# A change to a kernel

A Trainium2 kernel in raw Bass. Each change is traced through the code before it is run; then its result is given, and at the end why.

## The inputs

From the reference program:

~~~python
kernel_name = 'mk_gnn_resnorm_d4_gnn_r8_6d6cba'
~~~

The reference program's inputs, by name, type and shape:

~~~text
x: float32 [6250, 128]
src: int32 [106250]
dst: int32 [106250]
edge_attr_16: float32 [106250, 16]
edge_attr_4: float32 [106250, 4]
edge_attr_64: float32 [106250, 64]
node_vec1: float32 [6250, 1]
L0_gnn_Wl0: float32 [128, 256]
L0_gnn_bl0: float32 [256]
L0_gnn_Wr0: float32 [128, 256]
L0_gnn_g0: float32 [256]
L0_gnn_b0: float32 [256]
L0_gnn_Wl1: float32 [256, 256]
L0_gnn_bl1: float32 [256]
L0_gnn_Wr1: float32 [256, 256]
L0_gnn_g1: float32 [256]
L0_gnn_b1: float32 [256]
L0_gnn_Wp: float32 [256, 128]
L0_gnn_bp: float32 [128]
L2_gnn_W_sc0: float32 [32, 32]
L2_gnn_W_sc1: float32 [32, 32]
L2_gnn_W_l1_0: float32 [32, 32]
L2_gnn_W_l1_1: float32 [32, 32]
L2_gnn_W_fc1: float32 [64, 64]
L2_gnn_W_fc2: float32 [64, 128]
L2_gnn_W_l2_A0: float32 [32, 32]
L2_gnn_W_l2_B0: float32 [32, 32]
L2_gnn_W_l2_C1: float32 [32, 32]
L2_gnn_W_l2_D1: float32 [32, 32]
L2_gnn_W_l3_A: float32 [32, 1]
L2_gnn_W_l3_B: float32 [32, 1]
L3_gnn_W_ep: float32 [16, 16]
L3_gnn_b_ep: float32 [16]
L3_gnn_W_lin: float32 [128, 128]
L3_gnn_W_edge: float32 [16, 128]
L3_gnn_att_src: float32 [4, 32]
L3_gnn_att_dst: float32 [4, 32]
L3_gnn_att_edge: float32 [4, 32]
L3_gnn_bias: float32 [128]
L3_gnn_ln_g: float32 [128]
L3_gnn_ln_b: float32 [128]
~~~

## The kernel

This version passes the check below. Parts that the changes do not touch are left out, as marked.

~~~python
from contextlib import ExitStack
import numpy as np
import concourse.bass as bass
from concourse import mybir
F32 = mybir.dt.float32
I32 = mybir.dt.int32
BF16 = mybir.dt.bfloat16
ALU = mybir.AluOpType
ACT = mybir.ActivationFunctionType
AX_X = mybir.AxisListType.X
P = 128
N = 6250
# ... lines 13 to 17 left out
U = 8
# ... lines 19 to 30 left out
HID = 256
CH = 448
# ... lines 33 to 36 left out
G = 7
# ... lines 38 to 62 left out
    def __init__(self, eng, sem, base=0, took=None):
        self.eng, self.sem, self.base, self.n, self.took = eng, sem, base, 0, took
# ... lines 65 to 74 left out
def build(nc, a, out):
# ... lines 76 to 78 left out
    with ctx:
# ... lines 80 to 94 left out
        s = {
            "srcS": sb("srcS", [P, EROWS], I32),
            "dstS": sb("dstS", [P, EROWS]),
            "iota": sb("iota", [P, P]),
# ... lines 99 to 123 left out
        setup(nc, a, t, s)
        sage(nc, a, t, s)
        moebius(nc, a, t, s)
        equivariant(nc, a, t, s)
        gat(nc, a, t, s, out)
    return nc
def eights(eng, work):
    with eng.Fori(0, BODIES // 4) as i:
        for h in range(4):
            work(4 * i + h, 2 * i + h // 2, h)
    for h in range(BODIES % 4):
        work(BODIES // 4 * 4 + h, BODIES // 4 * 2 + h // 2, h)
def fours(eng, work):
    for h in range(BUFS):
        work(h, 0, h)
    with eng.Fori(1, BODIES // BUFS) as i:
        for h in range(BUFS):
            work(BUFS * i + h, i, h)
    for k in range(BODIES // BUFS * BUFS, BODIES):
        work(k, k // BUFS, k % BUFS)
def broadcast(ap, shape, axis):
    return ap.unsqueeze(axis).broadcast_to(shape)
def node_tiles(eng, s, i4):
# ... lines 147 to 155 stand in the diff
        def sb(name, shape, dt=F32):
            return ctx.enter_context(nc.sbuf_tensor(name, shape, dt))
        sem = Semaphores(nc, ctx, "su_")
        first_i = sb("first_i", [P, EROWS], I32)
        edge_i = sb("edge_i", [P, 2, 7, P], I32)
        edge_f = sb("edge_f", [P, 2, 7, P])
        col_i = sb("col_i", [P, EROWS], I32)
        col_f = sb("col_f", [P, EROWS])
        node_i = sb("node_i", [P, TILES], I32)
        iota_i = sb("iota_i", [P, P], I32)
        part_i = sb("part_i", [P, 1], I32)
        part_f = s["part"]
        part8_i = sb("part8_i", [P, 1], I32)
        part8 = sb("part8", [P, 1])
        row_i = sb("row_i", [P, 7], I32)
        row_f = sb("row_f", [P, 7])
        part128 = sb("part128", [P, 1])
        junk = sb("junk", [P, EROWS])
        cnt = sb("cnt", [P, 1])
        bound = sb("bound", [P, 1])
        reach = sb("reach", [P, EROWS], BF16)
        stT = sb("stT", [P, EROWS])
# ... lines 178 to 181 left out
        ps = ctx.enter_context(nc.psum_tensor("su_ps", [P, 8, 512], F32))
# ... lines 183 to 193 left out
        def _(pool):
            pool.iota(part_i[:], pattern=[[0, 1]], base=0, channel_multiplier=1).then_inc(iotas, 1)
            pool.iota(col_i[:], pattern=[[1, EROWS]], base=0, channel_multiplier=0).then_inc(iotas, 1)
            pool.iota(iota_i[:], pattern=[[1, P]], base=0, channel_multiplier=0).then_inc(iotas, 1)
            pool.iota(row_i[:], pattern=[[P, 7]], base=0, channel_multiplier=1).then_inc(iotas, 1)
            pool.iota(node_i[:], pattern=[[P, TILES]], base=0, channel_multiplier=1).then_inc(iotas, 1)
        @block.tensor
        def _(pe):
            pe.wait_ge(reach_ready, 1)
            for h in range(2):
                last = pe.matmul(ps[:, h, 0:2 * QUART], s["ones_h"][0:TILES, :], reach[0:TILES, h * 2 * QUART:(h + 1) * 2 * QUART],
                                 start=True, stop=True)
            last.then_inc(counted, 1)
            for q in range(4):
                pe.wait_ge(pick_ready, q + 1)
                for n in range(2):
                    for j, c in enumerate(chunks[q]):
                        last = pe.matmul(ps[:, 2 + q, 256 * n:256 * n + QUART], edge_f[:, n, c], pick[q][:, j], start=(j == 0),
                                         stop=(j == len(chunks[q]) - 1))
                last.then_inc(picked, 1)
        @block.vector
        def _(dve):
# ... lines 216 to 239 left out
            for q in range(4):
                for j, c in enumerate(chunks[q]):
                    do.put(dve.tensor_scalar(pick[q][:, j], stE[:, q * QUART:(q + 1) * QUART], row_f[:, c:c + 1], None, ALU.is_equal))
                do.sync()
                dve.sem_inc(pick_ready, 1)
            four = stT[0:1].rearrange("o (n f) -> o n f", f=4)
            do.put(dve.tensor_copy(s["iota"][:], iota_i[:]))
            do.put(dve.tensor_scalar(part8_i[:], part_i[:], 4, None, ALU.logical_shift_right))
            do(dve.tensor_copy(pack[:, 1], four[:, :, 3]))
            do.put(dve.tensor_copy(part8[:], part8_i[:]))
            for f in (2, 1, 0):
                do(dve.scalar_tensor_tensor(pack[:, f % 2], pack[:, (f + 1) % 2], 64.0, four[:, :, f], ALU.mult, ALU.add))
            do.put(dve.tensor_copy(s["stepT"][:], pack[:, 0]))
            do.put(dve.tensor_scalar(s["tri"][:], s["iota"][:], part_f[:], None, ALU.is_gt))
            do.put(dve.tensor_scalar(s["tri_f"][:], s["iota"][:], part_f[:], None, ALU.is_gt))
            do.put(dve.tensor_scalar(s["eighth"][:], s["iota"][:, 0:8], part8[:], None, ALU.is_equal))
            do.put(dve.tensor_scalar(s["ident"][:], s["iota"][:], part_f[:], None, ALU.is_equal))
            do.put(dve.tensor_copy(s["sval"][:, :, 0], node_i[:]))
            def steps(q):
# ... lines 259 to 261 left out
                do.put(dve.scalar_tensor_tensor(s["dstS"][:, cols], stT[:, cols], -float(P), ps[:, 2 + q, 256:256 + QUART],
# ... lines 263 to 266 left out
class LayerNorm:
    def __init__(self, ctx, nc, new_sem, name):
        sb = lambda n, shape: ctx.enter_context(nc.sbuf_tensor(f"{name}_ln_{n}", shape, F32))
        sem = lambda n: new_sem(f"ln_{n}")
# ... lines 271 to 283 left out
    def group(self, dve, g, v, out, sumsq=False):
        per_group = 3 * G + 1 + G * sumsq
        do = Chain(dve, self.own, g * per_group)
        rows = [v[:, bass.ds(g * G + u, 1)].rearrange("p o d -> p (o d)") for u in range(G)]
# ... lines 288 to 312 left out
def side_weights(sp, a, w1d, w2d, w_in):
    for h in range(2):
        half = slice(64 * h, 64 * h + 64)
        sp.dma_start(w1d[half, half], a["L2_gnn_W_fc1"]).then_inc(w_in, 16)
        for n, column in enumerate((2, 0, 1, 3)):
            sp.dma_start(w2d[half, P * h + 32 * n:P * h + 32 * n + 32],
                         a["L2_gnn_W_fc2"][:, 32 * column:32 * column + 32]).then_inc(w_in, 16)
def sage_first(nc, a, t, s):
    PRE = 4
    with ExitStack() as ctx:
        def sb(name, shape, dt=F32):
            return ctx.enter_context(nc.sbuf_tensor(f"s0_{name}", shape, dt))
        sem = Semaphores(nc, ctx, "s0_")
        ps = ctx.enter_context(nc.psum_tensor("s0_ps", [P, 8, 512], F32))
        agg = sb("agg", [P, TILES, P + 1])
        rows = sb("rows", [P, SLOTS, D])
        onehot = sb("onehot", [P, U, P])
# ... lines 330 to 342 left out
        wep = sb("wep", [P, 8, 16])
        bep = sb("bep", [P, 1])
        wedge = sb("wedge", [P, D])
        atte = sb("atte", [P, D])
        wa1 = sb("wa1", [P, 4])
        wa = sb("wa", [P, 8, 4])
        ystage = sb("ystage", [P, G, 3, HID], BF16)
        yrest = sb("yrest", [P, 3, HID])
        setup_in, w_in, edge_w_in = sem("setup_in"), sem("w_in"), sem("edge_w_in")
        w1d_zero, agg_zero, wa_own, wa_ready = sem("w1d_zero"), sem("agg_zero"), sem("wa_own"), sem("wa_ready")
        gathered = [sem(f"gathered{u}_") for u in range(SLOTS)]
        onehot_ready, step_done, added = sem("onehot_ready"), sem("step_done"), sem("added")
        es_in = [sem(f"es_in{b}_") for b in range(BUFS)]
        ea_in = [sem(f"ea_in{b}_") for b in range(BUFS)]
        w_out = [sem(f"w_out{b}_") for b in range(BUFS)]
        erow_out = [sem(f"erow_out{b}_") for b in range(BUFS)]
        e4_ready = sem("e4_ready")
        h_psum, h_ready, w_psum, w_ready = sem("h_psum"), sem("h_ready"), sem("w_psum"), sem("w_ready")
        eh_psum, eh_ready, ae_psum, erow_ready = sem("eh_psum"), sem("eh_ready"), sem("ae_psum"), sem("erow_ready")
        pre_psum, pre_ready = sem("pre_psum"), sem("pre_ready")
        rc_own, rc_ready, rc_out = sem("rc_own"), sem("rc_ready"), sem("rc_out")
        dense_ready, summed, hi_ready, rest_ready, mid_ready, staged = (
            sem("dense_ready"), sem("summed"), sem("hi_ready"), sem("rest_ready"), sem("mid_ready"), sem("staged"))
        stored = [sem(f"stored{u}_") for u in range(G)]
        h0_out = sem("h0_out")
        block = ctx.enter_context(nc.Block())
        N_SETUP = 16 * 4
        @block.sync
        def _(sp):
            for b in range(AHEAD):
                sp.dma_start(es[:, b], a["side64"][:, b * SIDE:(b + 1) * SIDE]).then_inc(es_in[b], 16)
            for tile, name in ((wep1, "W_ep"), (bep, "b_ep"), (wedge, "W_edge")):
                sp.dma_start(tile[:], a["eight_" + name]).then_inc(edge_w_in, 16)
            sp.dma_start(atte[:], a["L3_gnn_att_edge"].rearrange("h c -> (h c)").partition_broadcast(P)).then_inc(edge_w_in, 16)
            for b in range(AHEAD):
                sp.dma_start(ea[:, b], a["side16"][:, b * SIDE16:(b + 1) * SIDE16]).then_inc(ea_in[b], 16)
            sp.wait_ge(w1d_zero, 2)
            side_weights(sp, a, w1d, w2d, w_in)
            sp.dma_start(wl[:], a["L0_gnn_Wl0"]).then_inc(setup_in, 16)
            sp.dma_start(wr[:], a["L0_gnn_Wr0"]).then_inc(setup_in, 16)
            sp.dma_start(bl[:], a["L0_gnn_bl0"].rearrange("(o n) -> o n", o=1)).then_inc(setup_in, 16)
            sp.dma_start(xT[:], a["xT"]).then_inc(setup_in, 16)
            sp.wait_ge(rc_ready, 1)
            sp.dma_start(t["rc"].rearrange("(t p o) -> p t o", p=P, o=1), rc[:].unsqueeze(2),
                         allow_slow_non_contiguous=True).then_inc(rc_out, 16)
            h_rows = t["h0"].rearrange("(g u p) f -> g p u f", p=P, u=G)
            for n in range(TILES):
                sp.wait_ge(staged, n + 1)
                sp.dma_start(t["ys"][n * P:(n + 1) * P, :],
                             ystage[:, n % G].rearrange("p s d -> p (s d)")).then_inc(stored[n % G], 16)
# ... lines 393 to 406 left out
        def _(pool):
            for n in range(STEPS):
                if n % 4 == 0 and n >= SLOTS:
                    pool.wait_ge(step_done, n + 4 + CREDIT - SLOTS)
                pool.indirect_dma_start(rows[:, n % SLOTS, :], None, a["x"],
                                        bass.IndirectOffsetOnAxis(ap=s["srcS"][:, n:n + 1], axis=0)).then_inc(gathered[n % SLOTS], 16)
# ... lines 413 to 450 left out
        def _(pe):
# ... lines 452 to 454 left out
            def steps(k, lo, hi):
                for u in range(lo, hi):
# ... lines 457 to 459 left out
                    if u % 4 == 0:
                        pe.wait_ge(onehot_ready, 2 * k + u // 4 + 1)
                    pe.wait_ge(added, n + 1)
                    pe.matmul(ps[:, u % 4, P:P + 1], onehot[:, u], s["ones"][:, 0:1], start=True, stop=True)
                    pe.matmul(ps[:, u % 4, 0:P], rows[:, slot], onehot[:, u], start=True, stop=True).then_inc(step_done, 1)
            for k in range(BODIES):
# ... lines 466 to 476 left out
                pe.wait_ge(h_ready, k + 2)
                pe.wait_ge(w_ready, k + 1)
                for n in range(2):
                    last = pe.matmul(ps[:, 7, 2 * n * P:(2 * n + 2) * P], hT[:, n * P:(n + 1) * P], w2d[:],
                                     start=True, stop=True)
                last.then_inc(w_psum, 1)
                if PRE <= k < PRE + TILES:
                    if k == PRE:
                        pe.wait_ge(setup_in, N_SETUP)
                    n = k - PRE
                    pe.matmul(ps[:, 5, HID:2 * HID], xT[:, n * P:(n + 1) * P], wr[:], start=True, stop=False)
                    pe.matmul(ps[:, 5, HID:2 * HID], s["ones"][0:1, :], bl[:], start=False, stop=True).then_inc(pre_psum, 1)
                steps(k, 4, 6)
                pe.wait_ge(eh_ready, k + 2)
                pe.wait_ge(erow_ready, k + 1)
                pe.matmul(ps[:, 6, 0:32], eh[:], wa[:].rearrange("p n f -> p (n f)"), start=True,
                          stop=True).then_inc(ae_psum, 1)
                steps(k, 6, 8)
            pe.wait_ge(added, STEPS + 4)
            for n in range(TILES):
                if n >= 4:
                    pe.wait_ge(summed, n - 3)
                pe.matmul(ps[:, n % 4, 0:HID], agg[:, n, 0:P], wl[:], start=True, stop=True).then_inc(dense_ready, 1)
        @block.vector
        def _(dve):
            dve.memset(w1d[:], 0.0).then_inc(w1d_zero, 1)
            dve.memset(w2d[:], 0.0).then_inc(w1d_zero, 1)
            dve.memset(agg[:], 0.0).then_inc(agg_zero, 1)
            dve.sem_inc(h_ready, 1)
            dve.sem_inc(w_ready, 1)
            dve.sem_inc(eh_ready, 1)
            dve.sem_inc(erow_ready, 1)
            dve.sem_inc(added, 4)
            def compare(b):
                dve.wait_ge(step_done, max(4 * b + 4 + CREDIT - U, 0))
                one_hot(dve, s, onehot, b, b % 2).then_inc(onehot_ready, 1)
            compare(0)
            compare(1)
            dve.wait_ge(edge_w_in, 16 * 4)
            do = Chain(dve, wa_own)
            do(dve.tensor_tensor(wedge[:], wedge[:], atte[:], ALU.mult))
            do(dve.tensor_reduce(wa1[:], wedge[:].rearrange("p (h c) -> p h c", h=4), AX_X, ALU.add))
            do(dve.tensor_tensor(wep[:], broadcast(wep1[:], [P, 8, 16], 1), broadcast(s["eighth"][:], [P, 8, 16], 2), ALU.mult))
            dve.tensor_tensor(wa[:], broadcast(wa1[:], [P, 8, 4], 1), broadcast(s["eighth"][:], [P, 8, 4], 2),
                              ALU.mult).then_inc(wa_ready, 1)
            dve.wait_ge(agg_zero, 1)
            def one_hots(b, half):
                dve.wait_ge(step_done, 4 * b + 4 + CREDIT - U)
                one_hot(dve, s, onehot, b, half).then_inc(onehot_ready, 1)
            def add(k, u, tile):
                dve.wait_ge(step_done, U * k + u + 1 + CREDIT)
                dve.wait_ge(added, U * k + u + 4)
                into = agg[:, bass.ds(tile, 1), :].rearrange("p o n -> p (o n)")
                dve.tensor_tensor(into, into, ps[:, u % 4, 0:P + 1], ALU.add).then_inc(added, 1)
            def body(k, i, h, whole):
                later = not isinstance(i, int) or i > 0
                for u in range(U):
                    b = 2 * k + u // 4
                    if u % 4 == 0:
                        tiles = node_tiles(dve, s, b)
                        if u or not isinstance(k, int) or k:
                            if whole or u == 0:
                                one_hots(b + 1, (u // 4 + 1) % 2)
                    add(k, u, tiles[u % 4])
                    if u == 1:
                        dve.wait_ge(eh_psum, k + 1)
                        dve.tensor_scalar(eh[:], ps[:, 4, 0:P], bep[:, 0:1], 0.0, ALU.add, ALU.max).then_inc(eh_ready, 1)
                        dve.wait_ge(es_in[h], 16 * i + 16)
                        if later:
                            dve.wait_ge(w_out[h], 16 * i)
                        dve.tensor_copy(wrow[:, h, :, D:WW],
                                        es[:, h, 2 * P:SIDE].rearrange("p (n f) -> p n f", n=WB)).then_inc(e4_ready, 1)
                dve.wait_ge(ae_psum, k + 1)
                if later:
# ... lines 551 to 577 left out
def sage_second(nc, a, t, s):
    PAIRS = -(-TILES // 2)
    QUADS4 = -(-TILES // 4)
    with ExitStack() as ctx:
        def sb(name, shape, dt=F32):
            return ctx.enter_context(nc.sbuf_tensor(f"s1_{name}", shape, dt))
        sem = Semaphores(nc, ctx, "s1_")
        ps = ctx.enter_context(nc.psum_tensor("s1_ps", [P, 8, 512], F32))
# ... lines 586 to 589 left out
        onehot = sb("onehot", [P, U, P], BF16)
# ... lines 591 to 605 left out
        bias = onehot[:, 0:2].rearrange("p u n -> p (u n)").bitcast(F32)
# ... lines 607 to 620 left out
        tot, start = (spare[:, 3 * CH + n * P:3 * CH + (n + 1) * P] for n in (4, 5))
        rank = sb("rank", [P, TILES])
        setup_in, w_in, w1d_zero = sem("setup_in"), sem("w_in"), sem("w1d_zero")
        gathered = [sem(f"gathered{u}_") for u in range(SLOTS)]
        onehot_ready, step_done, added, agg_zero = sem("onehot_ready"), sem("step_done"), sem("added"), sem("agg_zero")
        es_in = [sem(f"es_in{b}_") for b in range(BUFS)]
        w_out = [sem(f"w_out{b}_") for b in range(BUFS)]
        e4_ready = sem("e4_ready")
        h_psum, h_ready, w_psum, w_ready = sem("h_psum"), sem("h_ready"), sem("w_psum"), sem("w_ready")
        hin_in = [sem(f"hin_in{u}_") for u in range(4)]
        own = sem("own")
        turned, yT_ready = sem("turned"), sem("yT_ready")
        var_ready, std_ready, bn_ready, const_psum, w_scaled = (sem("var_ready"), sem("std_ready"), sem("bn_ready"),
                                                                sem("const_psum"), sem("w_scaled"))
        sign_ready, pre_psum, pre_ready = sem("sign_ready"), sem("pre_psum"), sem("pre_ready")
        cum_ready, hist_ready, place_in, place_ready, place_free = (sem("cum_ready"), sem("hist_ready"), sem("place_in"),
                                                                    sem("place_ready"), sem("place_free"))
        rank_ready, sorted_out, sorted_in = sem("rank_ready"), sem("sorted_out"), sem("sorted_in")
        deg_ready, dmax_ready, plan_ready, span_in = sem("deg_ready"), sem("dmax_ready"), sem("plan_ready"), sem("span_in")
        mean_ready, dense_ready, sum_ready, relu_ready = (sem("mean_ready"), sem("dense_ready"), sem("sum_ready"),
                                                          sem("relu_ready"))
        wps_ready, bias_psum, bias_ready, projected, staged = (sem("wps_ready"), sem("bias_psum"), sem("bias_ready"),
                                                               sem("projected"), sem("staged"))
        x_in = [sem(f"x_in{u}_") for u in range(G)]
        x1_out = sem("x1_out")
        block = ctx.enter_context(nc.Block())
        N_SETUP = 16 * 10
        chunk = lambda c: slice(c * CH, (c + 1) * CH)
        half = lambda f: slice(f * P, (f + 1) * P)
        TURN = 2
        HIST = TURN + QUADS4 + 2
        CONST = TURN + PAIRS + 4
        OWN = CONST + 3
        PLACE = OWN + 1
        PLACED = PLACE + 2 * QUADS4 + 1
        @block.sync
        def _(sp):
            sp.sem_inc(ln.free, 1)
            for b in range(AHEAD):
                n = BODIES + b
                sp.dma_start(es[:, b], a["side64"][:, n * SIDE:(n + 1) * SIDE]).then_inc(es_in[b], 16)
            sp.wait_ge(w1d_zero, 2)
            side_weights(sp, a, w1d, w2d, w_in)
            def load_h(n):
                sp.dma_start(hin[:, n % 4], t["h0"][n * P:(n + 1) * P, :]).then_inc(hin_in[n % 4], 16)
            for n in range(4):
                load_h(n)
            sp.dma_start(wl[:], a["L0_gnn_Wl1"].rearrange("(k p) n -> p k n", p=P)).then_inc(setup_in, 16)
            sp.dma_start(wr[:], a["L0_gnn_Wr1"].rearrange("(k p) n -> p k n", p=P)).then_inc(setup_in, 16)
            for n, name in enumerate(("bl1", "g1", "b1", "g0", "b0")):
# ... lines 671 to 687 left out
            with sp.Fori(0, GROUPS) as g:
                sp.wait_ge(ln.ready, g + 1)
                sp.dma_start(rows_out[bass.ds(g, 1)].rearrange("o p u f -> (o p) u f"), x1).then_inc(x1_out, 16)
# ... lines 691 to 696 left out
        def _(pool):
            for n in range(STEPS):
                if n % 4 == 0 and n >= SLOTS:
                    pool.wait_ge(step_done, n + 4 + CREDIT - SLOTS)
                pool.indirect_dma_start(rows[:, n % SLOTS, :], None, t["ys"],
                                        bass.IndirectOffsetOnAxis(ap=s["srcS"][:, n:n + 1], axis=0)).then_inc(gathered[n % SLOTS], 16)
            pool.wait_ge(rank_ready, 1)
            for n in range(TILES):
                pool.indirect_dma_start(t["srt"][:, :], bass.IndirectOffsetOnAxis(ap=s["rank"][:, n:n + 1], axis=0),
                                        s["sval"][:, n, :], None).then_inc(sorted_out, 16)
            pool.wait_ge(deg_ready, 1)
            pool.partition_all_reduce(dmax[:], s["sdeg"][:], P, bass.bass_isa.ReduceOp.max).then_inc(dmax_ready, 1)
# ... lines 709 to 756 left out
        def _(pe):
            pe.sem_inc(step_done, CREDIT)
            pe.wait_ge(w_in, 160)
            def steps(k, lo, hi):
                for u in range(lo, hi):
# ... lines 762 to 764 left out
                    if u % 4 == 0:
                        pe.wait_ge(onehot_ready, 2 * k + u // 4 + 1)
                    pe.wait_ge(added, n + 1)
                    for f in range(2):
                        for part in range(3):
                            at = part * HID + f * P
                            last = pe.matmul(ps[:, u % 4, half(f)], rows[:, slot, at:at + P], onehot[:, u],
                                             start=(part == 0), stop=(part == 2))
                    last.then_inc(step_done, 1)
            def turn_pair(j):
                pe.wait_ge(yT_ready, j)
                for m in range(2):
                    n = 2 * j + m
                    if n < TILES:
                        pe.wait_ge(hin_in[n % 4], 16 * (n // 4) + 16)
                        for f in range(2):
                            last = pe.transpose(ps[:, 6, 256 * f + P * m:256 * f + P * m + P], hin[:, n % 4, half(f)], s["ident"][:])
                last.then_inc(turned, 1)
            def own_part(j):
# ... lines 784 to 787 left out
                for k in range(2):
                    pe.matmul(ps[:, 6, 0:CH], wr[:, k, half(f)], yT[:, k, chunk(c)], start=(k == 0), stop=False)
                pe.matmul(ps[:, 6, 0:CH], bwl[:, half(f)], sign[:, c % 2], start=False, stop=True).then_inc(pre_psum, 1)
            for k in range(BODIES):
# ... lines 792 to 798 left out
                for n in range(2):
                    last = pe.matmul(ps[:, 7, 2 * n * P:(2 * n + 2) * P], hT[:, n * P:(n + 1) * P], w2d[:],
                                     start=True, stop=True)
                last.then_inc(w_psum, 1)
# ... lines 803 to 809 left out
                if k == CONST:
                    pe.wait_ge(bn_ready, 1)
                    pe.wait_ge(yT_ready, PAIRS)
                    for f in range(2):
                        for m in range(2):
                            pe.matmul(ps[:, 6, f:f + 1], wr[:, m, half(f)], shift[:, m:m + 1], start=(m == 0), stop=(m == 1))
                    for m in range(2):
                        last = pe.matmul(ps[0:1, 6, 256:256 + HID], shift[:, m:m + 1], wl[:, m], start=(m == 0), stop=(m == 1))
                    last.then_inc(const_psum, 1)
# ... lines 819 to 822 left out
                if k >= PLACE and (k - PLACE) % 2 == 0 and (k - PLACE) // 2 < QUADS4:
# ... lines 824 to 826 left out
                    for m in range(many):
                        place = ps[:, 4, m * P:(m + 1) * P]
                        pe.matmul(place, s["ones_h"][:], cum[:, m], start=True, stop=False)
                        last = pe.matmul(place, s["tri"][:], oh[:, m], start=False, stop=True)
                    last.then_inc(place_ready, 1)
                steps(k, 4, 8)
            pe.wait_ge(pre_ready, 2 * NCH + 1)
            for n in range(2 * NCH):
                c, f = n // 2, n % 2
                if f == 0:
                    pe.wait_ge(mean_ready, c + 1)
                if n >= 4:
                    pe.wait_ge(sum_ready, n - 3)
                for k in range(2):
                    last = pe.matmul(ps[:, n % 4, 0:CH], wl[:, k, half(f)], agg[:, k, chunk(c)], start=(k == 0), stop=(k == 1))
                last.then_inc(dense_ready, 1)
            pe.wait_ge(wps_ready, 1)
            for k in range(2):
                last = pe.matmul(ps[0:1, 7, 0:D], shift[:, k:k + 1], wp[:, k], start=(k == 0), stop=(k == 1))
            last.then_inc(bias_psum, 1)
            pe.wait_ge(bias_ready, 1)
            pe.matmul(ps[:, 7, D:2 * D], s["ones"][0:1, :], bp[:], start=True, stop=True).then_inc(bias_psum, 1)
            for n in range(TILES):
                if n >= G:
                    pe.wait_ge(staged, n - G + 1)
                for f in range(2):
                    last = pe.matmul(ps[:, n % G, 0:D], yT[:, f, n * P:(n + 1) * P], wps[:, f], start=(f == 0), stop=(f == 1))
                last.then_inc(projected, 1)
        @block.vector
        def _(dve):
            do = Chain(dve, own)
            dve.memset(w1d[:], 0.0).then_inc(w1d_zero, 1)
            dve.memset(w2d[:], 0.0).then_inc(w1d_zero, 1)
            dve.memset(agg[:], 0.0).then_inc(agg_zero, 1)
            dve.sem_inc(h_ready, 1)
            dve.sem_inc(w_ready, 1)
            dve.sem_inc(added, 4)
            def one_hots(b):
                if b >= 2:
                    dve.wait_ge(step_done, 4 * b + 4 + CREDIT - U)
                one_hot(dve, s, onehot, b, b % 2).then_inc(onehot_ready, 1)
            def add(n, tile):
                dve.wait_ge(step_done, n + 1 + CREDIT)
                dve.wait_ge(added, n + 4)
                into = agg[:, :, bass.ds(tile * P, P)]
                dve.tensor_tensor(into, into, ps[:, n % 4, 0:HID].rearrange("p (k n) -> p k n", n=P), ALU.add).then_inc(added, 1)
            def key_hot(b):
                many = min(4, TILES - 4 * b)
                wide = [P, many, P]
                do(dve.tensor_tensor(oh[:, 0:many], broadcast(s["iota"][:], wide, 1),
                                     broadcast(key[:, 4 * b:4 * b + many], wide, 2), ALU.is_equal))
                return many
            def normalise(k):
                do(dve.reciprocal(scale[:], scale[:]))
                do(dve.tensor_tensor(scale[:], scale[:], vecs[:, k], ALU.mult))
                do(dve.tensor_tensor(shift[:], mv[:, :, 0], scale[:], ALU.mult))
                do(dve.tensor_tensor(shift[:], vecs[:, k + 1], shift[:], ALU.subtract))
            def side(k):
                if k == 0:
                    do.put(dve.memset(s["base"][:], 0.0))
                    do.put(dve.memset(s["plan_q"][:], 0.0))
                    do.put(dve.memset(cum[:, 0], 0.0))
                    do(dve.tensor_scalar(key[:], s["deg"][:], float(P - 1), -1.0, ALU.min, ALU.mult))
                    do(dve.tensor_scalar(key[:], key[:], float(P - 1), None, ALU.add))
                    do(dve.tensor_tensor_scan(cumdeg[:], s["ones"][:, 0:TILES], s["deg"][:], 0.0, ALU.mult, ALU.add))
                    do(dve.tensor_tensor(cumdeg[:], cumdeg[:], s["deg"][:], ALU.subtract))
# ... lines 893 to 943 left out
                if k > PLACE and (k - PLACE) % 2 == 1 and b < QUADS4:
                    many = min(4, TILES - 4 * b)
                    dve.wait_ge(place_ready, b + 1)
                    do(dve.tensor_tensor(junk[:, 0:many * P].rearrange("p (t k) -> p t k", k=P),
                                         ps[:, 4, 0:many * P].rearrange("p (t k) -> p t k", k=P), broadcast(start, [P, many, P], 1), ALU.add))
# ... lines 949 to 974 left out
            def mean(c):
                dve.tensor_tensor(agg[:, :, chunk(c)], agg[:, :, chunk(c)], broadcast(rcb[:, chunk(c)], [P, 2, CH], 1),
# ... lines 977 to 1067 left out
def span_sources(pool, a, s, n):
    return pool.indirect_dma_start(s["span_src"][:, n, 0:SPAN], None, a["src"].rearrange("(e o) -> e o", o=1),
                                   bass.IndirectOffsetOnAxis(ap=s["span_at"][:, 0, n:n + 1], axis=0))
def span_scores(pool, t, s, into, n):
    return pool.indirect_dma_start(into, None, t["edge"].rearrange("(e o) -> e o", o=1),
                                   bass.IndirectOffsetOnAxis(ap=s["span_at"][:, 1, n:n + 1], axis=0))
# ... lines 1074 to 1082 left out
def moebius(nc, a, t, s):
    EPS = 1e-7
    TURN_OPS = 4 * NG + 37
    with ExitStack() as ctx:
        def sb(name, shape, dt=F32):
            return ctx.enter_context(nc.sbuf_tensor(f"mb_{name}", shape, dt))
        sem = Semaphores(nc, ctx, "mb_")
# ... lines 1090 to 1139 left out
        def _(pool):
            pool.sem_inc(src_ready, 1)
            for n in range(TILES):
                pool.indirect_dma_start(xd[:, n, :], None, t["x1"],
                                        bass.IndirectOffsetOnAxis(ap=s["perm"][:, n:n + 1], axis=0)).then_inc(nodes_in, 16)
            with pool.Fori(0, span_count(pool, s)) as c:
                for p, lo, hi in phases(turn_counts(pool, s)):
                    with pool.Fori(lo, hi) as b:
                        for r in range(2):
                            pool.wait_ge(idx_ready[r], b + 1)
                            pool.sem_inc(took, 1)
                            for g in range(p + 1):
                                pool.wait_ge(consumed[r][g], b + 1)
                                pool.sem_inc(took, 1)
                                for n in range(PART[g].start, PART[g].stop):
                                    pool.indirect_dma_start(rows[:, r, n, :], None, t["x1"],
                                                            bass.IndirectOffsetOnAxis(ap=idx[:, r, n:n + 1], axis=0)
# ... lines 1157 to 1164 left out
            for n in range(TILES):
                if n % G == 0:
                    pool.wait_ge(ln.ready, n // G + 1)
                pool.indirect_dma_start(t["x2"][:, :], bass.IndirectOffsetOnAxis(ap=s["perm"][:, n:n + 1], axis=0),
# ... lines 1169 to 1171 left out
        def _(act):
            with act.Fori(0, span_count(act, s)) as c:
# ... lines 1174 to 1178 left out
                for p, lo, hi in phases(turns):
                    with act.Fori(lo, hi) as b:
                        for r in range(2):
# ... lines 1182 to 1184 left out
                            act.copy(idx[:, r, 0:UPTO[p]],
                                     s["span_src"][:, 0:UPTO[p], bass.ds(2 * b + (2 + r), 1)].rearrange("p t o -> p (t o)")
# ... lines 1187 to 1201 left out
        def _(dve):
# ... lines 1203 to 1207 left out
            def turn(do, before, p, b, r):
                T = UPTO[p]
# ... lines 1210 to 1228 left out
                do.put(dve.tensor_scalar(valid, s["span_deg"][:, 0:T], s["iota"][:, bass.ds(2 * b + r, 1)], None, ALU.is_gt))
# ... lines 1230 to 1345 left out
            ln.vector(dve, fold, lambda g, u: fold[:, bass.ds(g * G + u, 1)].rearrange("p o d -> p (o d)"))
def load_weights(eng, t, wrow, q, r, first):
    e = eng.snap(4 * q - first).with_bounds(min_val=0, max_val=WTILES - 4)
    return eng.dma_start(wrow[:, r].rearrange("p n f -> p (n f)"), t["w"][:, bass.ds(e * WW, 4 * WW)])
def equivariant(nc, a, t, s):
    MC = 320
    with ExitStack() as ctx:
        def sb(name, shape, dt=F32):
            return ctx.enter_context(nc.sbuf_tensor(f"eq_{name}", shape, dt))
        sem = Semaphores(nc, ctx, "eq_")
        ps = ctx.enter_context(nc.psum_tensor("eq_ps", [P, 8, 512], F32))
# ... lines 1357 to 1364 left out
        fscale = sb("fscale", [P, TILES])
        frow = sb("frow", [P, SLOTS, D])
        wrow = sb("wrow", [P, 4, 4, WW])
        pb = sb("pb", [P, 2, 4, 4, 2, 32])
        msg = sb("msg", [P, 2, 4, MC])
        onehot = sb("onehot", [P, U, P])
        m2 = sb("m2", [P, 3, D + 1])
        rowscale = sb("rowscale", [P, 1])
        mt = sb("mt", [P, 2, 3, P])
        ang = sb("ang", [P, TILES])
        r_ = [sb(f"r{n}", [P, TILES]) for n in range(4)]
        ln = LayerNorm(ctx, nc, sem, "eq")
        xout = sb("xout", [P, G, D])
        x_in, w_zero, w_in = sem("x_in"), sem("w_zero"), sem("w_in")
        own = sem("own")
        xt_psum, xt_ready, f_psum, f_ready = sem("xt_psum"), sem("xt_ready"), sem("f_psum"), sem("f_ready")
        f_out = [sem(f"f_out{n}") for n in range(4)]
        f_all = sem("f_all")
        step_done, onehot_ready = sem("step_done"), sem("onehot_ready")
        gathered = [sem(f"gathered{u}") for u in range(SLOTS)]
        w_row_in = [sem(f"w_row_in{r}") for r in range(4)]
        pb_ready, msg_ready, added = sem("pb_ready"), sem("msg_ready"), sem("added")
        mt_psum, mt_ready, c_psum, c_ready = sem("mt_psum"), sem("mt_ready"), sem("c_psum"), sem("c_ready")
        trig, trig_back = sem("trig"), sem("trig_back")
        stored, sp_took = sem("stored"), sem("sp_took")
        block = ctx.enter_context(nc.Block())
        @block.sync
        def _(sp):
            sp.sem_inc(ln.free, 1)
            sp.dma_start(x2[:], t["x2"].rearrange("(t p) d -> p t d", p=P)).then_inc(x_in, 16)
            sp.dma_start(attr[:].unsqueeze(2), a["attr"].rearrange("(t p) o -> p t o", p=P),
                         allow_slow_non_contiguous=True).then_inc(x_in, 16)
            sp.wait_ge(w_zero, 2)
            sp.dma_start(m1[0:32, 0:32], a["L2_gnn_W_l1_0"]).then_inc(w_in, 16)
            sp.dma_start(m1[0:32, P:P + 32], a["L2_gnn_W_sc0"]).then_inc(w_in, 16)
            for d in range(3):
                sp.dma_start(m1[32 + d:P:3, 32 + 32 * d:64 + 32 * d], a["L2_gnn_W_l1_1"]).then_inc(w_in, 16)
                sp.dma_start(m1[32 + d:P:3, P + 32 + d:2 * P:3], a["L2_gnn_W_sc1"],
                             allow_slow_non_contiguous=True).then_inc(w_in, 16)
            sp.dma_start(m2[0:32, 0, 0:32], a["L2_gnn_W_l2_A0"]).then_inc(w_in, 16)
            sp.dma_start(m2[0:32, 0, D:D + 1], a["L2_gnn_W_l3_A"]).then_inc(w_in, 16)
            for d in range(3):
                at = 32 + 32 * d
                sp.dma_start(m2[at:at + 32, 0, 0:32], a["L2_gnn_W_l2_B0"]).then_inc(w_in, 16)
                sp.dma_start(m2[at:at + 32, 0, D:D + 1], a["L2_gnn_W_l3_B"]).then_inc(w_in, 16)
                sp.dma_start(m2[at - 32:at, 1, 32 + d:D:3], a["L2_gnn_W_l2_C1"],
                             allow_slow_non_contiguous=True).then_inc(w_in, 16)
                n, at = ((1, 96), (2, 0), (2, 32))[d]
                sp.dma_start(m2[at:at + 32, n, 32 + d:D:3], a["L2_gnn_W_l2_D1"],
                             allow_slow_non_contiguous=True).then_inc(w_in, 16)
# ... lines 1415 to 1421 left out
            with sp.Fori(0, GROUPS) as g:
                sp.wait_ge(ln.ready, g + 1)
                sp.dma_start(rows_out[bass.ds(g, 1)].rearrange("o p u f -> (o p) u f"), xout[:]).then_inc(stored, 16)
# ... lines 1425 to 1427 left out
        def _(pool):
            pool.wait_ge(f_all, 1)
            for n in range(STEPS):
# ... lines 1431 to 1433 left out
                pool.indirect_dma_start(frow[:, n % SLOTS, :], None, t["f"],
                                        bass.IndirectOffsetOnAxis(ap=s["srcS"][:, n:n + 1], axis=0)).then_inc(gathered[n % SLOTS], 16)
        @block.scalar
        def _(act):
# ... lines 1438 to 1442 left out
            with act.Fori(0, QUADS // 4) as i:
                for r in range(4):
# ... lines 1445 to 1447 left out
                    for u in range(4):
                        at = act.snap(u + tiles[0] - tiles[u]).with_bounds(min_val=0, max_val=u) if u else 0
                        for f in range(4):
                            lo = 0 if f == 0 else 64
                            last = act.activation(pb[:, r % 2, u, f].rearrange("p c w -> p (c w)"),
                                                  wrow[:, r, bass.ds(at, 1), lo:lo + 64].rearrange("p o f -> p (o f)"),
                                                  ACT.Copy, scale=wrow[:, r, bass.ds(at, 1), D + f])
                    last.then_inc(pb_ready, 1)
# ... lines 1456 to 1465 left out
        def _(pe):
# ... lines 1467 to 1481 left out
            with pe.Fori(0, QUADS // 2) as i:
                for r in range(2):
                    q = 2 * i + r
                    pe.wait_ge(onehot_ready, q + 1)
                    pe.wait_ge(msg_ready, q + 3)
                    for u in range(4):
                        pe.wait_ge(added, 4 * q + u + 1)
                        pe.matmul(ps[:, 4 * r + u, 0:MC], onehot[:, 4 * r + u], msg[:, r, u], start=True,
                                  stop=True).then_inc(step_done, 1)
            def second(n):
                pe.wait_ge(mt_ready, n + 1)
                if n >= 2:
                    pe.wait_ge(c_ready, n - 1)
                for k in range(3):
                    rows = 64 if k == 2 else P
                    last = pe.matmul(ps[:, 6 + n % 2, 0:D + 1], mt[0:rows, n % 2, k], m2[0:rows, k], start=(k == 0), stop=(k == 2))
                last.then_inc(c_psum, 1)
            pe.wait_ge(added, STEPS + 8)
            for n in range(TILES):
                if n >= 2:
                    pe.wait_ge(mt_ready, n - 1)
                for k in range(3):
                    cols = 64 if k == 2 else P
                    last = pe.transpose(ps[0:cols, 4 + n % 2, k * P:(k + 1) * P], acc[:, n, k * P:k * P + cols], s["ident"][:])
                last.then_inc(mt_psum, 1)
                if n:
                    second(n - 1)
            second(TILES - 1)
        @block.vector
        def _(dve):
            do = Chain(dve, own)
            dve.memset(m1[:], 0.0).then_inc(w_zero, 1)
            dve.memset(m2[:], 0.0).then_inc(w_zero, 1)
            dve.sem_inc(added, 8)
            dve.sem_inc(msg_ready, 2)
            do.put(dve.memset(acc[:], 0.0))
            do.put(dve.memset(mt[:], 0.0))
            do(dve.tensor_scalar(rowscale[:], s["part"][:], 32.0, 1.0 / 3.0 ** 0.5 - 1.0, ALU.is_ge, ALU.mult))
            do(dve.tensor_scalar(rowscale[:], rowscale[:], 1.0, None, ALU.add))
            dve.wait_ge(x_in, 32)
            dve.wait_ge(w_in, 16 * 22)
            do(dve.tensor_scalar(fscale[:], attr[:], 1.0 / 32.0 ** 0.5, None, ALU.mult))
            do(dve.tensor_scalar(m2[:, 0], m2[:, 0], rowscale[:], None, ALU.mult))
            def features(n):
                dve.wait_ge(f_psum, n + 1)
                if n >= 4:
                    dve.wait_ge(f_out[n % 4], 16 * (n // 4))
                do.put(dve.tensor_copy(sc[:, n], ps[:, 2 + n % 2, P:2 * P]))
                dve.tensor_scalar(fst[:, n % 4], ps[:, 2 + n % 2, 0:P], fscale[:, n:n + 1], None, ALU.mult).then_inc(f_ready, 1)
            for n in range(TILES):
                dve.wait_ge(xt_psum, n + 1)
                if n >= 2:
                    dve.wait_ge(f_psum, n - 1)
                dve.tensor_copy(xt[:, n % 2], ps[:, n % 2, 0:P]).then_inc(xt_ready, 1)
                if n:
                    features(n - 1)
            features(TILES - 1)
            def one_hots(q, r):
                dve.wait_ge(step_done, 4 * q + 4)
                one_hot(dve, s, onehot, q, r % 2).then_inc(onehot_ready, 1)
            def message(part, q, i, r):
                if part == 0:
                    dve.wait_ge(step_done, 4 * q + 4)
                    dve.wait_ge(pb_ready, q + 5)
                    for u in range(4):
                        dve.wait_ge(gathered[4 * r + u], 16 * i + 16)
                by = "p u (k w) -> p u k w"
                p4, mm = pb[:, r % 2], msg[:, r % 2]
                f4 = frow[:, 4 * r:4 * r + 4].rearrange(by, w=32)
                wide = [P, 4, 3, 32]
                if part == 0:
                    dve.tensor_tensor(mm[:, :, 0:P].rearrange(by, w=32), p4[:, :, :, 1], f4, ALU.mult)
                elif part == 1:
                    dve.tensor_tensor(mm[:, :, P:P + 96].rearrange(by, w=32), p4[:, :, 1:4, 0],
                                      f4[:, :, 0].unsqueeze(2).broadcast_to(wide), ALU.mult)
                else:
                    dve.tensor_tensor(mm[:, :, P + 96:MC].rearrange(by, w=32), p4[:, :, 0, 0].unsqueeze(2).broadcast_to(wide),
                                      f4[:, :, 1:4], ALU.mult).then_inc(msg_ready, 1)
            def add(q, r, u, tile):
                n = 4 * q + u
                dve.wait_ge(step_done, n + 1 + 8)
                dve.wait_ge(added, n + 8)
                into = acc[:, bass.ds(tile, 1), :].rearrange("p o c -> p (o c)")
                dve.tensor_tensor(into, into, ps[:, 4 * (r % 2) + u, 0:MC], ALU.add).then_inc(added, 1)
            def turn(i, r, ahead):
                q = 4 * i + r
# ... lines 1568 to 1631 left out
def gat(nc, a, t, s, out):
# ... lines 1633 to 1635 left out
    with ExitStack() as ctx:
        def sb(name, shape, dt=F32):
            return ctx.enter_context(nc.sbuf_tensor(f"gt_{name}", shape, dt))
        sem = Semaphores(nc, ctx, "gt_")
        ps = ctx.enter_context(nc.psum_tensor("gt_ps", [P, 8, 512], F32))
# ... lines 1641 to 1699 left out
        def _(pool):
            with pool.Fori(0, span_count(pool, s)) as c:
# ... lines 1702 to 1710 left out
                for n in range(TILES):
                    pool.indirect_dma_start(own_row[:, n, :], None, t["h"],
                                            bass.IndirectOffsetOnAxis(ap=s["perm"][:, n:n + 1], axis=0)).then_inc(nodes_in, 16)
                for p, lo, hi in phases(turn_counts(pool, s)):
                    with pool.Fori(lo, hi) as b:
                        for r in range(2):
                            pool.wait_ge(idx_ready[r], b + 1)
                            pool.sem_inc(took, 1)
                            for g in range(p + 1):
                                pool.wait_ge(consumed[r][g], b + 1)
                                pool.sem_inc(took, 1)
                                for n in range(PART[g].start, PART[g].stop):
                                    pool.indirect_dma_start(rows[:, r, n, :], None, t["h"],
                                                            bass.IndirectOffsetOnAxis(ap=idx[:, r, n:n + 1], axis=0)
# ... lines 1725 to 1728 left out
            for n in range(TILES):
                pool.indirect_dma_start(rows[:, 0, n, 0:D], None, t["x3"],
                                        bass.IndirectOffsetOnAxis(ap=s["perm"][:, n:n + 1], axis=0)).then_inc(x_back, 16)
            for n in range(TILES):
# ... lines 1733 to 1735 left out
                pool.indirect_dma_start(out[:, :], bass.IndirectOffsetOnAxis(ap=s["perm"][0:real, n:n + 1], axis=0),
# ... lines 1737 to 1739 left out
        def _(act):
            with act.Fori(0, span_count(act, s)) as c:
# ... lines 1742 to 1746 left out
                for p, lo, hi in phases(turns):
                    T = UPTO[p]
                    with act.Fori(lo, hi) as b:
                        for r in range(2):
# ... lines 1751 to 1753 left out
                            act.copy(idx[:, r, 0:T],
                                     s["span_src"][:, 0:T, bass.ds(2 * b + (2 + r), 1)].rearrange("p t o -> p (t o)")
# ... lines 1756 to 1785 left out
        def _(dve):
# ... lines 1787 to 1815 left out
            def turn(do, before, p, b, r):
                T = UPTO[p]
                four = [P, T, heads]
                aek = scores_in[:, 0:T, bass.ds(2 * b + r, 1)].rearrange("p t o f -> p t (o f)")
                al, sc, dn, old, new = alpha[:, 0:T], scores[:, 0:T], den[:, 0:T], top[:, 1 - r, 0:T], top[:, r, 0:T]
                adst = own_row[:, 0:T, D + heads:HW]
                valid4 = valid[:, 0:T].unsqueeze(2).broadcast_to(four)
                do.put(dve.tensor_scalar(valid[:, 0:T], s["span_deg"][:, 0:T], s["iota"][:, bass.ds(2 * b + r, 1)], None, ALU.is_gt))
# ... lines 1824 to 1831 left out
                do(dve.tensor_tensor(sc, al, limit_[:, 0:T].unsqueeze(2).broadcast_to(four), ALU.min))
# ... lines 1833 to 1906 left out
            into = lambda g, u: acc[:, bass.ds(g * G + u, 1)].rearrange("p o d -> p (o d)")
            wide7 = [P, G, D]
            with dve.Fori(0, GROUPS) as g:
                mine = bass.ds(g * G, G)
# ... lines 1911 to 1959 left out
~~~

## The check

Each version is built for the chip and then run in the instruction-level simulator with its race detector on. The run must end, and the outputs must be finite and agree with the reference within bounds. A version can fail by a data race, a semaphore race, a deadlock, NaN or inf, wrong values, a read of memory that it has not written, or a refusal by the build. The simulator fills memory that was never written with NaN and refuses most reads of bytes that still belong to an earlier tile. The race detector takes semaphore waits and drains, with what follows from them, as order. Queue order serves between TensorE's matmuls and transposes, except in the row-tile case below; on another engine it does not order a compute instruction's write after an earlier compute instruction's read, whatever the distance. It also counts as data races, when nothing orders them, two engines on one PSUM bank and 32-partition quadrant, reads included; two matmuls from different row tiles of one tiling mode into one bank and quadrant; and two Pool instructions in which different Q7 cores both read or both write the same 16 partitions, the cores being counted from each operand's start partition. A wait on an engine's compute instruction covers its earlier compute instructions. Most reads of SBUF or PSUM bytes last written under another tensor's name are refused, padding included.

## Change 1, to the kernel above

~~~diff
--- before.py
+++ after.py
@@ -147,9 +147,9 @@
     word = eng.value_load(s["stepT"][0:1, bass.ds(i4, 1)], min_val=0, max_val=(1 << 24) - 1)
     return [eng.snap((word >> (6 * n)) & 63).with_bounds(min_val=0, max_val=TILES - 1) for n in range(4)]
 def one_hot(dve, s, onehot, b, half):
-    four = [P, 4, P]
-    return dve.tensor_tensor(onehot[:, 4 * half:4 * half + 4], broadcast(s["iota"][:], four, 1),
-                             broadcast(s["dstS"][:, bass.ds(4 * b, 4)], four, 2), ALU.is_equal)
+    for j in range(4):
+        last = dve.tensor_scalar(onehot[:, 4 * half + j], s["iota"][:], s["dstS"][:, bass.ds(4 * b + j, 1)], None, ALU.is_equal)
+    return last
 def setup(nc, a, t, s):
     QUART = EROWS // 4
     with ExitStack() as ctx:
~~~

### Trace

1. The diff has one hunk, in `one_hot`. The single `tensor_tensor` over `onehot[:, 4 * half:4 * half + 4]` becomes four `tensor_scalar` instructions. Each writes `onehot[:, 4 * half + j]`, reads `s["iota"][:]`, and takes `s["dstS"][:, bass.ds(4 * b + j, 1)]` as pointer scalar. The function returns the last of them. Callers are `compare` and `one_hots` in `sage_first`, `one_hots` in `sage_second`, and `one_hots` in `equivariant`. No buffer, PSUM bank or semaphore is added.

2. Values. The old form gave onehot[p, j, n] = (iota[p, n] == dstS[p, 4b + j]), since `dstS` was unsqueezed on axis 2 and `iota` on axis 1. In the new form, instruction j fixes column 4b + j as a per-partition scalar and runs n over 128. For b = 0, half = 0, slots 0..3 take columns 0..3; for b = 1, half = 1, slots 4..7 take columns 4..7; for b = 101, half = 1, slots 4..7 take columns 404..407. The result is the same element by element.

3. Operand legality. The output slice `onehot[:, 4 * half + j]` is [128, 128] and the input `s["iota"]` is [P, P], so shapes match. The scalar slice is [128, 1]. `sb` in `build` gives `dstS` no dtype argument, while `srcS` next to it gets I32. Setup writes `-float(P)` multiples into `dstS`, and the old code compared it with float `iota`. Is a pointer scalar at a register-held column legal? `moebius` has `s["iota"][:, bass.ds(2 * b + r, 1)], None, ALU.is_gt)` in a `tensor_scalar` inside a Fori, which is this very form. `is_equal` with a [P, 1] scalar appears in `s["ident"]`. The Trainium skill's Vector engine page says a [P, 1] operand is read per partition at its own dtype, which settles the hardware side.

4. Output dtype. `onehot` is F32 in `sage_first` and `equivariant`, and `BF16` in `sage_second`. A comparison yields 0 or 1, exact in BF16. All operands are in SBUF, so the narrow PSUM write rule does not arise.

5. Index bounds. `bass.ds(4 * b, 4)` reached column 4b + 3; the last new slice `ds(4 * b + 3, 1)` reaches the same column. No caller's b changes, so no access goes further. A `half` held in a register would already have had to form the old slice; the callers print `b % 2`, `r % 2` and `(u // 4 + 1) % 2`.

6. Does one increment announce all four writes? The callers do `.then_inc(onehot_ready, 1)` on the returned `last`, so `onehot_ready` still rises by one per group. In `sage_first` PE waits `2 * k + u // 4 + 1`: 1 at k = 0, u = 0; 2 at u = 4; 22 at k = 10, u = 4. The counts match. Instructions j = 0..2 carry no increment, but the check says a wait on an engine's compute instruction covers its earlier compute instructions, so PE's wait orders slots 0..2 as well as slot 3.

7. Overwriting a half still being read. Every caller that reuses a half puts its wait before the call: `dve.wait_ge(step_done, 4 * b + 4 + CREDIT - U)` in the sage phases. With U = 8 and b = 2 the threshold is 4 + CREDIT; PE seeds CREDIT in `sage_second`, so this means four finished steps, 0..3, exactly the readers of half 0. At b = 50 it means steps through 195, the readers of group 48. In `equivariant` it is `4 * q + 4`; its seed is in left-out lines, but the wait still precedes all four writes. A wait ahead of the first instruction holds the later three too. Write against the earlier write is ordered through PE: `onehot_ready`, then the matmul, then `step_done`.

8. Among the four themselves, the destinations are disjoint 128-element slots and the sources are only read. `iota` and `dstS` are written in `setup`, a separate phase which the old instruction relied on for the same bytes under the same names. None reads its neighbour's output, so the stale same-engine read of a [P, 1] statistic has no producer here.

9. Could the new instructions hang the Vector engine? Each has one SBUF tensor input and a scalar, all starting at partition 0, so none is an instruction with inputs in different quadrants. A 2-port mode may block Pool for a time, which alters timing only. `Chain` counts are untouched, since `one_hot` never passes through `do`.

10. Later users: `bias` in `sage_second` aliases `onehot[:, 0:2]`; its writer is left out, but slots 0 and 1 are now written by instructions ahead of the counted one, so the same wait covers them. Extra register values for 4b + j are three more per call; nothing printed shows a limit near.

11. Weighing: no fault follows from the printed lines. The riskiest new access is the unsignalled write of slots 0..2, closed by `return last` under `.then_inc(onehot_ready, 1)` and PE's `onehot_ready` wait. The forecast is a pass, with a small remainder for register use at build.

Verdict before the run: it passes the check (chance of passing: 92 in 100).

### Result

The version passed the check. It also gave the right result on a Trainium2 chip.

## Why change 1 passed

A near version failed with a data race:

~~~text
PsumBankConflict: PSUM bank conflict (core 0): DVE READ(s0_ps) and the earlier PE WRITE(s0_ps) both use PSUM bank 6, partitions 0-31, and nothing orders them: the earlier instruction is PE instruction #41 and engine DVE is only synchronized with PE instructions through #34.
Prior Instruction I-4922 :  PE Matmult wait:S[s0_erow_ready]>=1 out=[dt.float32@s0_ps_set+3072:[[4096, 128], [1, 32]]] in=[dt.float32@s0_wa_set:[[32, 128], [1, 32]], dt.float32@s0_eh_set:[[128, 128], [1, 128]]] start_tensor_calc=True stop_tensor_calc=True tile_size=(128, 128) tile_position=(0, 0)  update:S[s0_ae_psum]++1
[cut]
~~~

From that version to this one (the hunks that bear on the fault; 8 others are left out):

~~~diff
--- before.py
+++ after.py
@@ -147,8 +147,8 @@
     word = eng.value_load(s["stepT"][0:1, bass.ds(i4, 1)], min_val=0, max_val=(1 << 24) - 1)
     return [eng.snap((word >> (6 * n)) & 63).with_bounds(min_val=0, max_val=TILES - 1) for n in range(4)]
-def one_hot(dve, s, onehot, b, half, iota):
-    four = [P, 4, P]
-    return dve.tensor_tensor(onehot[:, 4 * half:4 * half + 4], broadcast(iota, four, 1),
-                             broadcast(s["dstS"][:, bass.ds(4 * b, 4)], four, 2), ALU.is_equal)
+def one_hot(dve, s, onehot, b, half):
+    for j in range(4):
+        last = dve.tensor_scalar(onehot[:, 4 * half + j], s["iota"][:], s["dstS"][:, bass.ds(4 * b + j, 1)], None, ALU.is_equal)
+    return last
 def setup(nc, a, t, s):
     QUART = EROWS // 4
@@ -366,5 +366,4 @@
         stored = [sem(f"stored{u}_") for u in range(G)]
         h0_out = sem("h0_out")
-        iota, iota_in = ps[:, 6, P:2 * P], sem("iota_in")
         block = ctx.enter_context(nc.Block())
         N_SETUP = 16 * 4
@@ -526,5 +523,5 @@
             def one_hots(b, half):
                 dve.wait_ge(step_done, 4 * b + 4 + CREDIT - U)
-                one_hot(dve, s, onehot, b, half, iota).then_inc(onehot_ready, 1)
+                one_hot(dve, s, onehot, b, half).then_inc(onehot_ready, 1)
             def add(k, u, tile):
                 dve.wait_ge(step_done, U * k + u + 1 + CREDIT)
~~~

The easiest place to break is where `one_hot` reads its comparison row while PE is busy. Here it reads `s["iota"][:]`, an SBUF tensor, so it touches no PSUM bank.

The near version set `iota, iota_in = ps[:, 6, P:2 * P], sem("iota_in")` and `one_hots` in `sage_first` passed that `iota` to `one_hot`. PE writes columns 0 to 31 of the same bank with `pe.matmul(ps[:, 6, 0:32], eh[:]`. The columns are disjoint, but the check and the PSUM page's collision rule go by bank and quadrant. The message names a DVE read and that matmul, in bank 6.

The matmul's wait is `s0_erow_ready>=1`, so k = 0. The part of the message shown does not name the DVE instruction; likely it is `one_hots(b + 1, ...)` at u = 4 of body 0. Its threshold is 4 + CREDIT, steps 0 to 3, whereas the matmul follows `steps(k, 4, 6)`. DVE's `dve.wait_ge(ae_psum, k + 1)` comes only after the u loop.

The split into four keeps its own order: waits stand before all four writes, and the returned `last` carries `onehot_ready`. By the check's rule, a wait on it covers the three before it.

The trace in hindsight. Step 4's "All operands are in SBUF" decides it, with steps 6 and 7 closing the order of the four writes.

Step 10's "three more per call" is false for `compare(0)` and `compare(1)`: b is a Python number there, so 4b + j is a constant and takes no register.

Step 3's "inside a Fori" for the `moebius` form rested on left-out lines, as the Vector loop around `turn` is not printed. The `equivariant` seed in step 7 is also unprinted.

The pass settles the register doubt at build and the scalar at a register-held column. The chip's right result settles values for that run.

To carry over. When the operands of a repeated Vector instruction are changed, check which memory each lies in: one in PSUM needs order against every TensorE write to that bank and quadrant, even at disjoint columns. When one compute instruction becomes several on the same engine, check that the waits precede the first and the increment sits on the last.
